# Schedule of the second half's relative-logit units among the first-pass logits in the attention phase's opening block

A Trainium2 kernel in raw Bass, reviewed for correctness before it was run.

## The reference

~~~python
import numpy as np
import jax
import jax.numpy as jnp
def _softmax(x, axis=-1):
    return jax.nn.softmax(x, axis=axis)
def _gelu(x):
    return jax.nn.gelu(x, approximate=True)
def _silu(x):
    return jax.nn.silu(x)
def _sigmoid(x):
    return jax.nn.sigmoid(x)
def _layernorm(x, axis=-1, eps=1e-5):
    m = jnp.mean(x, axis=axis, keepdims=True)
    v = jnp.var(x, axis=axis, keepdims=True)
    return (x - m) / jnp.sqrt(v + eps)
def _scatter_add(tgt, idx, src, axis=0):
    return tgt.at[idx].add(src)
def _segment_sum(src, seg, n):
    return jax.ops.segment_sum(src, seg, n)
kernel_name = 'mk_conv_attn_hybrid_d2_conv_nhwc256_8cb289'
def setup_inputs(seed: int = 0):
    np.random.seed(seed)
    _w = jnp.asarray
    def _rec_inputs():
        import jax
        import jax.numpy as jnp
        _gk = jax.random.key(seed)
        x = -0.0005207 + 1.001 * jax.random.normal(jax.random.fold_in(_gk, 1), (8, 32, 32, 256), jnp.float32)
        return x
    x = _rec_inputs()
    def _L0_conv_setup():
        import jax, jax.numpy as jnp
        import numpy as np
        from jax import lax
        NH = 8
        DK = 64
        DV = 64
        DKH = DK // NH
        DVH = DV // NH
        H = W = 32
        CIN = 256
        FILTERS = 256
        def rel_to_abs(x):
            B, N, L, _ = x.shape
            x = jnp.pad(x, ((0, 0), (0, 0), (0, 0), (0, 1)))
            flat = x.reshape(B, N, L * 2 * L)
            flat = jnp.pad(flat, ((0, 0), (0, 0), (0, L - 1)))
            final = flat.reshape(B, N, L + 1, 2 * L - 1)
            return final[:, :, :L, L - 1:]
        def rel_logits_1d(q, rel_k, h, w, perm):
            B = q.shape[0]
            rel = jnp.einsum('bnxyd,md->bnxym', q, rel_k)
            rel = rel.reshape(B, NH * h, w, 2 * w - 1)
            rel = rel_to_abs(rel)
            rel = rel.reshape(B, NH, h, w, w)[:, :, :, None]
            rel = jnp.broadcast_to(rel, (B, NH, h, h, w, w))
            rel = jnp.transpose(rel, perm)
            return rel.reshape(B, NH, h * w, h * w)
        key = jax.random.key(seed)
        ks = jax.random.split(key, 6)
        s = lambda fan_in: 1.0 / np.sqrt(fan_in)
        return {'x': jax.random.normal(ks[0], (8, H, W, CIN), jnp.float32), 'conv_w': jax.random.normal(ks[1], (3, 3, CIN, FILTERS - DV), jnp.float32) * s(9 * CIN), 'conv_b': jnp.zeros((FILTERS - DV,), jnp.float32), 'qkv_w': jax.random.normal(ks[2], (CIN, 2 * DK + DV), jnp.float32) * s(CIN), 'qkv_b': jnp.zeros((2 * DK + DV,), jnp.float32), 'attn_w': jax.random.normal(ks[3], (DV, DV), jnp.float32) * s(DV), 'attn_b': jnp.zeros((DV,), jnp.float32), 'key_rel_w': jax.random.normal(ks[4], (2 * W - 1, DKH), jnp.float32), 'key_rel_h': jax.random.normal(ks[5], (2 * H - 1, DKH), jnp.float32)}
    _L0_conv_all = _L0_conv_setup()
    _L0_conv_in = {k: v for k, v in _L0_conv_all.items() if k in ('conv_w', 'conv_b', 'qkv_w', 'qkv_b', 'attn_w', 'attn_b', 'key_rel_w', 'key_rel_h', )}
    del _L0_conv_all
    def _L1_attn_setup():
        import jax, jax.numpy as jnp
        import numpy as np
        B, S, D, U = (8, 2048, 256, 128)
        key = jax.random.key(seed)
        ks = jax.random.split(key, 5)
        inputs = jax.random.normal(ks[0], (B, S, D), dtype=jnp.float32)
        W_q = jax.random.normal(ks[1], (D, U), dtype=jnp.float32) * (1.0 / np.sqrt(D))
        W_k = jax.random.normal(ks[2], (D, U), dtype=jnp.float32) * (1.0 / np.sqrt(D))
        W_v = jax.random.normal(ks[3], (D, U), dtype=jnp.float32) * (1.0 / np.sqrt(D))
        W_o = jax.random.normal(ks[4], (U, D), dtype=jnp.float32) * (1.0 / np.sqrt(U))
        b_o = jnp.zeros((D,), dtype=jnp.float32)
        return {'inputs': inputs, 'W_q': W_q, 'W_k': W_k, 'W_v': W_v, 'W_o': W_o, 'b_o': b_o}
    _L1_attn_all = _L1_attn_setup()
    _L1_attn_in = {k: v for k, v in _L1_attn_all.items() if k in ('W_q', 'W_k', 'W_v', 'W_o', 'b_o', )}
    del _L1_attn_all
    def _L1_ffn_setup():
        import math
        import jax, jax.numpy as jnp
        import numpy as np
        CAPACITY_FACTOR = 1.25
        TOP_K = 2
        LN_EPS = 1e-05
        def _layer_norm(x, gamma, beta):
            mu = jnp.mean(x, axis=-1, keepdims=True)
            var = jnp.var(x, axis=-1, keepdims=True)
            return (x - mu) * jax.lax.rsqrt(var + LN_EPS) * gamma + beta
        key = jax.random.key(seed)
        ks = jax.random.split(key, 4)
        B, S, D, F, E = (8, 4096, 256, 512, 8)
        x = jax.random.normal(ks[0], (B, S, D), dtype=jnp.float32)
        Wr = jax.random.normal(ks[1], (D, E), dtype=jnp.float32) / np.sqrt(D)
        br = jnp.zeros((E,), jnp.float32)
        W1 = jax.random.normal(ks[2], (E, D, F), dtype=jnp.float32) / np.sqrt(D)
        b1 = jnp.zeros((E, F), jnp.float32)
        W2 = jax.random.normal(ks[3], (E, F, D), dtype=jnp.float32) / np.sqrt(F)
        b2 = jnp.zeros((E, D), jnp.float32)
        gamma = jnp.ones((D,), jnp.float32)
        beta = jnp.zeros((D,), jnp.float32)
        return {'x': x, 'Wr': Wr, 'br': br, 'W1': W1, 'b1': b1, 'W2': W2, 'b2': b2, 'gamma': gamma, 'beta': beta}
    _L1_ffn_all = _L1_ffn_setup()
    _L1_ffn_in = {k: v for k, v in _L1_ffn_all.items() if k in ('Wr', 'br', 'W1', 'b1', 'W2', 'b2', 'gamma', 'beta', )}
    del _L1_ffn_all
    return {
        "x": x,
        "L0_conv_conv_w": _L0_conv_in["conv_w"],
        "L0_conv_conv_b": _L0_conv_in["conv_b"],
        "L0_conv_qkv_w": _L0_conv_in["qkv_w"],
        "L0_conv_qkv_b": _L0_conv_in["qkv_b"],
        "L0_conv_attn_w": _L0_conv_in["attn_w"],
        "L0_conv_attn_b": _L0_conv_in["attn_b"],
        "L0_conv_key_rel_w": _L0_conv_in["key_rel_w"],
        "L0_conv_key_rel_h": _L0_conv_in["key_rel_h"],
        "L1_attn_W_q": _L1_attn_in["W_q"],
        "L1_attn_W_k": _L1_attn_in["W_k"],
        "L1_attn_W_v": _L1_attn_in["W_v"],
        "L1_attn_W_o": _L1_attn_in["W_o"],
        "L1_attn_b_o": _L1_attn_in["b_o"],
        "L1_ffn_Wr": _L1_ffn_in["Wr"],
        "L1_ffn_br": _L1_ffn_in["br"],
        "L1_ffn_W1": _L1_ffn_in["W1"],
        "L1_ffn_b1": _L1_ffn_in["b1"],
        "L1_ffn_W2": _L1_ffn_in["W2"],
        "L1_ffn_b2": _L1_ffn_in["b2"],
        "L1_ffn_gamma": _L1_ffn_in["gamma"],
        "L1_ffn_beta": _L1_ffn_in["beta"],
    }
def reference(x, L0_conv_conv_w, L0_conv_conv_b, L0_conv_qkv_w, L0_conv_qkv_b, L0_conv_attn_w, L0_conv_attn_b, L0_conv_key_rel_w, L0_conv_key_rel_h, L1_attn_W_q, L1_attn_W_k, L1_attn_W_v, L1_attn_W_o, L1_attn_b_o, L1_ffn_Wr, L1_ffn_br, L1_ffn_W1, L1_ffn_b1, L1_ffn_W2, L1_ffn_b2, L1_ffn_gamma, L1_ffn_beta):
    import jax
    import jax.numpy as jnp
    def _L0_conv_ref(x, conv_w, conv_b, qkv_w, qkv_b, attn_w, attn_b, key_rel_w, key_rel_h):
        import jax, jax.numpy as jnp
        import numpy as np
        from jax import lax
        NH = 8
        DK = 64
        DV = 64
        DKH = DK // NH
        DVH = DV // NH
        H = W = 32
        CIN = 256
        FILTERS = 256
        def rel_to_abs(x):
            B, N, L, _ = x.shape
            x = jnp.pad(x, ((0, 0), (0, 0), (0, 0), (0, 1)))
            flat = x.reshape(B, N, L * 2 * L)
            flat = jnp.pad(flat, ((0, 0), (0, 0), (0, L - 1)))
            final = flat.reshape(B, N, L + 1, 2 * L - 1)
            return final[:, :, :L, L - 1:]
        def rel_logits_1d(q, rel_k, h, w, perm):
            B = q.shape[0]
            rel = jnp.einsum('bnxyd,md->bnxym', q, rel_k)
            rel = rel.reshape(B, NH * h, w, 2 * w - 1)
            rel = rel_to_abs(rel)
            rel = rel.reshape(B, NH, h, w, w)[:, :, :, None]
            rel = jnp.broadcast_to(rel, (B, NH, h, h, w, w))
            rel = jnp.transpose(rel, perm)
            return rel.reshape(B, NH, h * w, h * w)
        B = x.shape[0]
        conv_out = lax.conv_general_dilated(x, conv_w, window_strides=(1, 1), padding='SAME', dimension_numbers=('NHWC', 'HWIO', 'NHWC')) + conv_b
        kqv = jnp.einsum('bhwc,co->bhwo', x, qkv_w) + qkv_b
        k = kqv[..., :DK]
        q = kqv[..., DK:2 * DK] * DKH ** (-0.5)
        v = kqv[..., 2 * DK:]
        def split_heads(t, d):
            return t.reshape(B, H, W, NH, d).transpose(0, 3, 1, 2, 4)
        qh = split_heads(q, DKH)
        kh = split_heads(k, DKH)
        vh = split_heads(v, DVH)
        qf = qh.reshape(B, NH, H * W, DKH)
        kf = kh.reshape(B, NH, H * W, DKH)
        vf = vh.reshape(B, NH, H * W, DVH)
        logits = jnp.einsum('bnid,bnjd->bnij', qf, kf)
        rel_w = rel_logits_1d(qh, key_rel_w, H, W, (0, 1, 2, 4, 3, 5))
        qh_t = qh.transpose(0, 1, 3, 2, 4)
        rel_h = rel_logits_1d(qh_t, key_rel_h, W, H, (0, 1, 4, 2, 5, 3))
        logits = logits + rel_w + rel_h
        weights = jax.nn.softmax(logits, axis=-1)
        attn = jnp.einsum('bnij,bnjd->bnid', weights, vf)
        attn = attn.reshape(B, NH, H, W, DVH).transpose(0, 2, 3, 1, 4).reshape(B, H, W, DV)
        attn = jnp.einsum('bhwc,co->bhwo', attn, attn_w) + attn_b
        return jnp.concatenate([conv_out, attn], axis=3)
    def _L1_attn_ref(inputs, W_q, W_k, W_v, W_o, b_o):
        import jax, jax.numpy as jnp
        import numpy as np
        B, S, D, U = (8, 2048, 256, 128)
        Q = jnp.einsum('bsd,du->bsu', inputs, W_q)
        K = jnp.einsum('bsd,du->bsu', inputs, W_k)
        V = jnp.einsum('bsd,du->bsu', inputs, W_v)
        scale = 1.0 / jnp.sqrt(jnp.asarray(U, dtype=inputs.dtype))
        attn = jnp.einsum('bqu,bku->bqk', Q, K) * scale
        w = jax.nn.softmax(attn, axis=-1)
        out = jnp.einsum('bqk,bku->bqu', w, V)
        return jnp.einsum('bsu,ud->bsd', out, W_o) + b_o + inputs
    def _L1_ffn_ref(x, Wr, br, W1, b1, W2, b2, gamma, beta):
        import math
        import jax, jax.numpy as jnp
        import numpy as np
        CAPACITY_FACTOR = 1.25
        TOP_K = 2
        LN_EPS = 1e-05
        def _layer_norm(x, gamma, beta):
            mu = jnp.mean(x, axis=-1, keepdims=True)
            var = jnp.var(x, axis=-1, keepdims=True)
            return (x - mu) * jax.lax.rsqrt(var + LN_EPS) * gamma + beta
        B, S, D = x.shape
        E = Wr.shape[1]
        N = B * S
        K = TOP_K
        logits = jnp.mean(x, axis=1) @ Wr + br
        routing_weights = jax.nn.softmax(logits, axis=-1)
        capacity = float(math.ceil(N * CAPACITY_FACTOR / E))
        expected_loads = routing_weights.sum(axis=0) * (N / B)
        scale = jnp.where(expected_loads > capacity, capacity / expected_loads, 1.0)
        routing_weights = jax.nn.softmax(routing_weights * scale, axis=-1)
        rw_tok = jnp.broadcast_to(routing_weights[:, None, :], (B, S, E)).reshape(N, E)
        top_w, top_i = jax.lax.top_k(rw_tok, K)
        top_w = jax.nn.softmax(top_w, axis=-1)
        xf = x.reshape(N, D)
        h = jax.nn.gelu(jnp.einsum('nd,edf->enf', xf, W1) + b1[:, None, :], approximate=False)
        y = jnp.einsum('enf,efd->end', h, W2) + b2[:, None, :]
        w_dense = jnp.zeros((N, E), x.dtype).at[jnp.arange(N)[:, None], top_i].add(top_w)
        out = jnp.einsum('ne,end->nd', w_dense, y).reshape(B, S, D)
        out = _layer_norm(out + x, gamma, beta)
        return out
    def _gn(v, G=32, eps=1e-5):
        B_, H_, W_, C_ = v.shape
        g = v.reshape(B_, H_, W_, G, C_ // G)
        m = jnp.mean(g, axis=(1, 2, 4), keepdims=True)
        s = jnp.var(g, axis=(1, 2, 4), keepdims=True)
        return ((g - m) / jnp.sqrt(s + eps)).reshape(v.shape)
    def _ln_c(v, eps=1e-6):
        m = jnp.mean(v, axis=-1, keepdims=True)
        s = jnp.var(v, axis=-1, keepdims=True)
        return (v - m) / jnp.sqrt(s + eps)
    def _ln_t(v, eps=1e-5):
        m = jnp.mean(v, axis=-1, keepdims=True)
        s = jnp.var(v, axis=-1, keepdims=True)
        return (v - m) / jnp.sqrt(s + eps)
    def _to_tokens(v):
        B_, H_, W_, C_ = v.shape
        return v.reshape(B_, H_ * W_, C_)
    def _from_tokens(t, like):
        return t.reshape(like.shape)
    x = x + _L0_conv_ref(_gn(x), L0_conv_conv_w, L0_conv_conv_b, L0_conv_qkv_w, L0_conv_qkv_b, L0_conv_attn_w, L0_conv_attn_b, L0_conv_key_rel_w, L0_conv_key_rel_h)
    t = _to_tokens(x)
    t = t + _L1_attn_ref(_ln_t(t), L1_attn_W_q, L1_attn_W_k, L1_attn_W_v, L1_attn_W_o, L1_attn_b_o)
    t = t + _L1_ffn_ref(_ln_t(t), L1_ffn_Wr, L1_ffn_br, L1_ffn_W1, L1_ffn_b1, L1_ffn_W2, L1_ffn_b2, L1_ffn_gamma, L1_ffn_beta)
    x = _from_tokens(t, x)
    return x
_drawn_inputs = setup_inputs
def setup_inputs(seed=0):
    import zlib
    import numpy as np
    out = dict(_drawn_inputs(seed))
    spreads = {'L0_conv_conv_b': (0.0, 0.1),
     'L0_conv_qkv_b': (0.0, 0.1),
     'L0_conv_attn_b': (0.0, 0.1),
     'L1_attn_b_o': (0.0, 0.1),
     'L1_ffn_br': (0.0, 0.1),
     'L1_ffn_b1': (0.0, 0.562),
     'L1_ffn_b2': (0.0, 0.434),
     'L1_ffn_gamma': (1.0, 0.2),
     'L1_ffn_beta': (0.0, 0.274)}
    factors = {}
    for name, (base, spread) in spreads.items():
        noise = np.random.default_rng([zlib.crc32(name.encode()), seed]).standard_normal(out[name].shape)
        drawn = base * np.exp(spread * noise) if base else spread * noise
        out[name] = jnp.asarray(drawn.astype(out[name].dtype))
    for name, factor in factors.items():
        out[name] = (out[name] * factor).astype(out[name].dtype)
    return out
~~~

## The kernel before

This version passed the check below.

Parts that the change does not touch are left out, as marked.

~~~python
import concourse.bass as bass
from concourse import mybir
from contextlib import ExitStack
f32 = mybir.dt.float32
f32r = mybir.dt.float32r
ALU = mybir.AluOpType
ACT = mybir.ActivationFunctionType
AX = mybir.AxisListType
P = 128
B, H, W, C = 8, 32, 32, 256
TOK = H * W
TT = TOK // P
KC = C // P
NH, DH = 8, 8
DK = NH * DH
CONV_OUT = C - DK
TAPS = 9
HP, WP = H + 2, W + 2
HALF = TOK // 2
GROUPS = 2
HG = NH // GROUPS
REL = 2 * W - 1
GN_SIZE = 8
U = 128
E, F, TOPK = 8, 512, 2
FC = F // P
FIRST = B // 2
# ... lines 28 to 43 left out
def conv_phase(nc, x, conv_w, conv_b, qkv_w, qkv_b, rel_w, rel_h, q_all, bd_hi, bd_lo, hl, rel_stored, mixT_d, kq_d, rel_d, va_d):
    with ExitStack() as ctx:
        sb = lambda name, shape, dt=f32: ctx.enter_context(nc.sbuf_tensor(name, shape, dt))
        sem = lambda name: ctx.enter_context(nc.semaphore(name))
# ... lines 48 to 86 left out
        acc = [ctx.enter_context(nc.psum_tensor(f"c_acc{i}", [P, HALF], f32)) for i in range(4)]
        wide = [ctx.enter_context(nc.psum_tensor(f"c_wide{i}", [P, TOK], f32)) for i in range(2)]
# ... lines 89 to 102 left out
        UNITS = [("kq", 0), ("conv0", 0), ("kq", 1), ("conv0", 1), ("v", 0), ("conv1", 0), ("v", 1), ("conv1", 1)]
        UNITS_REL = UNITS[:5] + [("rel", 0), ("rel", 1), UNITS[5], ("rel", 2), ("rel", 3), UNITS[6], ("rel", 4), ("rel", 5),
                                 UNITS[7], ("rel", 6), ("rel", 7)]
        RU = len(UNITS_REL) - len(UNITS)
        later = lambda b: isinstance(b, int) and b >= FIRST
        units = lambda b: UNITS_REL if later(b) else UNITS
        before = lambda b: FIRST * len(UNITS) + (b - FIRST) * len(UNITS_REL) if later(b) else b * len(UNITS)
        done = lambda b, what, t: before(b) + units(b).index((what, t)) + 1
        bank = lambda b, what, t: units(b).index((what, t)) % 4
        read = lambda b, what, t: before(b) // 4 + units(b).index((what, t)) // 4 + 2
        KQ_DMAS = 4 * GROUPS
# ... lines 114 to 128 left out
        with nc.Block() as block:
# ... lines 130 to 378 left out
                    dve.drain()
                    low(*split)
                clear(1)
                relative_keys()
                all_images(dve, image)
            @block.tensor
            def _(pe):
                def turn(p, first=False):
                    pe.wait_ge(x_loaded, p * 16 + 16)
                    for c in range(KC):
                        if c == 1 and not first:
                            pe.wait_ge(va_ready, p)
                        for t in range(TT):
                            m = nc.tensor.transpose(wide[c][:, t * P:(t + 1) * P], xtok[:, t, c * P:(c + 1) * P], ident[:])
                        m.then_inc(x_turned, 1)
                def group_mean(p):
                    pe.wait_ge(stats_ready, p + 1)
                    nc.tensor.matmul(wide[0][:, 0:2 * KC], gavg[:], cms[:].rearrange("p s c -> p (s c)"),
                                     start=True, stop=True).then_inc(gmean_ready, 1)
                def group_dev(p):
                    pe.wait_ge(dev_ready, p + 1)
                    nc.tensor.matmul(wide[1][:, 0:KC], gavg[:], dev[:], start=True, stop=True).then_inc(gdev_ready, 1)
                all_taps = [(t // 3, t % 3, t) for t in range(TAPS)]
                centre = [(1, 1, None)]
                HI, LO = y_hi, y_lo
                parts = {"kq": (((wkq_hi, HI), (wkq_hi, LO), (wkq_lo, HI)), centre),
                         "conv0": (((w0_hi, HI), (w0_hi, LO), (w0_lo, HI)), all_taps),
                         "v": (((wv_hl, HI), (wv_hl, LO)), centre),
                         "conv1": (((w1_hl, HI), (w1_hl, LO)), all_taps)}
                weights_split = {"kq": (w_split, 1), "conv0": (w0_split, KC), "v": (w_split, 2), "conv1": (w_split, 3)}
                def relative(b, n, u):
                    wh, g = (b - FIRST) % 2, (b - FIRST) // 2
                    pe.wait_ge(q_ready, FIRST + 1)
                    pe.wait_ge(bd_ready, 2 * GROUPS)
                    for j in range(4):
                        i = 4 * n + j
                        q = q_all[:, 0:FIRST, i::W] if wh == 0 else q_all[:, 0:FIRST, i * W:(i + 1) * W]
                        for k, bdp in enumerate((bd_hi, bd_lo)):
                            m = nc.tensor.matmul(rel_bank(u)[:, j], bdp[:, wh, g, HG * (W - 1 - i):HG * (2 * W - 1 - i)], q,
                                                 start=k == 0, stop=k == 1, skip_group_check=True)
                    m.then_inc(unit_done, 1)
                def unit(b, s, what, t):
                    u = bank(b, what, t)
                    pe.wait_ge(unit_read[u], read(b, what, t) - 1)
                    if what == "rel":
                        relative(b, t, u)
                        return
                    pe.wait_ge(*weights_split[what])
                    pairs, taps = parts[what]
                    n, total = 0, len(pairs) * KC * len(taps)
                    rows = t * (H // 2)
                    for k in range(KC):
                        for dy, dx, tap in taps:
                            for wt, y in pairs:
                                m = nc.tensor.matmul(image_rows(acc[u][:]), wt[:, k, :] if tap is None else wt[:, k, tap, :],
                                                     y[s][:, k, rows + dy:rows + dy + H // 2, dx:dx + W],
                                                     start=n == 0, stop=n == total - 1)
                                n += 1
                    m.then_inc(unit_done, 1)
                def image(b, s, prefetch):
                    pe.wait_ge(y_ready, b * KC + KC)
                    for what, t in units(b):
                        unit(b, s, what, t)
                        if prefetch and (what, t) == ("kq", 0):
                            turn(b + 1)
                        if prefetch and (what, t) == ("conv0", 0):
                            group_mean(b + 1)
                        if prefetch and (what, t) == ("conv0", 1):
                            group_dev(b + 1)
                    pe.wait_ge(unit_read[bank(b, "v", 1)], read(b, "v", 1))
                    if prefetch:
                        pe.wait_ge(gvar_ready, b + 2)
                    for t in range(TT):
                        m = nc.tensor.matmul(wide[1][:, t * DK:(t + 1) * DK], vT[:, t * P:(t + 1) * P], fold[:],
                                             start=True, stop=True)
                    m.then_inc(va_turned, 1)
                for free in unit_read:
                    pe.sem_inc(free, 1)
                pe.sem_inc(va_turned, 1)
                pe.wait_ge(consts, 2)
                turn(0, first=True)
                group_mean(0)
                group_dev(0)
                all_images(pe, image)
def attention_phase(nc, q_all, bd_hi, bd_lo, shared, first_stored, kq_d, rel_d, va_d, att_d):
    NG = B * GROUPS
    BUFS = 3
    ROW_W, ROW_H = (0, W), (2 * W, 2 * W + H // 2)
    ROW_Q = 2 * W + H
    ROW_M = ROW_Q + 3 * DH
    with ExitStack() as ctx:
        sb = lambda name, shape, dt=f32: ctx.enter_context(nc.sbuf_tensor(name, shape, dt))
        sem = lambda name: ctx.enter_context(nc.semaphore(name))
        ident = sb("a_ident", [P, P])
        ones_hot = sb("a_ones_hot", [P, HALF])
        qf = [sb(f"a_qf{i}", [P, HG, 2, TOK], f32r) for i in range(BUFS - 1)]
        qf.append(q_all[:].rearrange("p (h a) n -> p h a n", a=2))
        kf = [sb(f"a_kf{i}", [P, HG, TOK], f32r) for i in range(BUFS - 1)]
        nmax = sb("a_nmax", [P, HG, TT])
        mrow = sb("a_mrow", [2 * TT, HG // 2, P], f32r)
        sm = [ctx.enter_context(nc.psum_tensor(f"a_sm{i}", [P, TOK], f32)) for i in range(2)]
        made = sem("a_made")
        built = [sem(f"a_built{i}") for i in range(BUFS)]
        loaded = [sem(f"a_loaded{i}") for i in range(BUFS)]
        max_loaded = [sem(f"a_max_loaded{h}") for h in range(HG)]
        rel_done, rel_hi, rel_lo = sem("a_rel_done"), sem("a_rel_hi"), sem("a_rel_lo")
        sm_done, sm_read = sem("a_sm_done"), sem("a_sm_read")
        st_done, exp_done, pv_done = sem("a_st_done"), sem("a_exp_done"), sem("a_pv_done")
        out_ready, out_stored = sem("a_out_s"), sem("a_out_stored")
        LOADS = 4 + 4 + 6 + 3 + 1
        AHEAD = TT // 2
        def first_pass_units(whole):
            units, step = [], 0
            for d, h, t in [(0, h, t) for h in range(HG) for t in range(TT)][AHEAD:] + [(1, 0, t) for t in range(AHEAD) if whole]:
                if t == 0 and h % 2 == 0:
                    units.append((step, "turn", 0, (h - 1) % HG, 0))
                units.append((step, "logits", d, h, t))
                step += 1
            return units if whole else units + [(step, "turn", 0, HG - 1, 0)]
        first_pass_of = {whole: first_pass_units(whole) for whole in (True, False)}
        NU = len(first_pass_of[True])
        unit_at = {whole: {unit[1:]: k for k, unit in enumerate(units)} for whole, units in first_pass_of.items()}
        units_before = lambda n: AHEAD + n * NU
        STEPS = TT * HG
        NS = 2 * STEPS
        def all_groups(eng, period):
            steps = (NG - 3) // BUFS
            period(0, 0, True, True)
            with eng.Fori(1, (steps - 1) * BUFS + 2, BUFS) as n:
                for i in range(BUFS):
                    period(n + i, (1 + i) % BUFS, True, True)
            for n in range(1 + steps * BUFS, NG):
                period(n, n % BUFS, n < NG - 1, n + 2 < NG)
        both_halves = ones_hot[:].rearrange("p (a n) -> p a n", a=1).to_broadcast([P, 2, HALF])
        def load_queries(sp, n, j):
            kq_g = kq_d.rearrange("b g a k (h d) n -> (b g) a k d h n", d=DH)[n]
            rel_g = rel_d.rearrange("b g w a (j h) n -> (b g) w a j h n", h=HG)[n]
            for part in range(2):
                for half in range(2):
                    dst = bits(qf[j][:])
                    r = ROW_W[part]
                    sp.dma_start(dst[r:r + W, :, half, :], rel_g[0, part]).then_inc(loaded[j], 16)
                    r = ROW_H[part]
                    sp.dma_start(dst[r:r + H // 2, :, half, :], rel_g[1, part, half * H // 2:(half + 1) * H // 2]
                                 ).then_inc(loaded[j], 16)
            for row, qpart in enumerate((0, 0, 1)):
                r = ROW_Q + DH * row
                for half in range(2):
                    sp.dma_start(bits(qf[j][:])[r:r + DH, :, half, :], kq_g[qpart, 1]).then_inc(loaded[j], 16)
        def load_keys(sp, n, j):
            kq_g = kq_d.rearrange("b g a k (h d) n -> (b g) a k d h n", d=DH)[n]
            for row, kpart in enumerate((0, 1, 0)):
                r = ROW_Q + DH * row
                sp.dma_start(bits(kf[j][:])[r:r + DH], kq_g[kpart, 0]).then_inc(loaded[j], 16)
        def maxima(sp, n, j, whole):
            for h in range(HG):
                for half in range(2):
                    if half == 0:
                        sp.wait_ge(sm_read, units_before(n) + unit_at[whole]["turn", 0, h | 1, 0] + 1)
                    sp.dma_start(bits(qf[j][:])[ROW_M:ROW_M + 1, h, half, :].rearrange("a (t p) -> a t p", p=P),
                                 bits(mrow[h % 2 * TT:(h % 2 + 1) * TT, h // 2, :])).then_inc(max_loaded[h], 16)
        def logits_max(dve, before, k, h, t):
            dve.wait_ge(sm_done, before + k + 1)
            nc.vector.tensor_reduce(nmax[:, h, t:t + 1], sm[k % 2][:], axis=AX.X, op=ALU.max, negate=True).then_inc(sm_read, 1)
        def first_pass_maxima(dve, n, whole, only=None):
            for k, (step, what, d, h, t) in enumerate(first_pass_of[whole]):
                if only not in (None, step):
                    continue
                if what == "logits":
                    logits_max(dve, units_before(n), k, h, t)
                else:
                    dve.wait_ge(sm_done, units_before(n) + k + 1)
                    if not (isinstance(n, int) and n == 0):
                        for head in (h - 1, h):
                            dve.wait_ge(max_loaded[head], n * 32)
                    nc.vector.tensor_copy(mrow[:, h // 2, :], sm[k % 2][0:2 * TT, 0:P]).then_inc(sm_read, 1)
        def logits(pe, j, before, k, h, t, half):
            if half == 0 and not (isinstance(before, int) and before + k < 2):
                pe.wait_ge(sm_read, before + k - 1)
            cols = slice(half * HALF, (half + 1) * HALF)
            m = nc.tensor.matmul(sm[k % 2][:, cols], qf[j][0:ROW_M, h, half, t * P:(t + 1) * P],
                                 kf[j][0:ROW_M, h, cols], start=True, stop=True)
            if half == 1:
                m.then_inc(sm_done, 1)
        def first_pass(pe, n, j, whole, s, half, va_after=0):
            for k, (step, what, d, h, t) in enumerate(first_pass_of[whole]):
                if step == s and what == "logits":
                    if d == 1 and t == half == 0:
                        pe.wait_ge(loaded[(j + 1) % BUFS], times_loaded(n + 1, (j + 1) % BUFS) - va_after)
                    logits(pe, (j + d) % BUFS, units_before(n), k, h, t, half)
                elif step == s and half == 0:
                    pe.wait_ge(sm_read, units_before(n) + k - 1)
                    pe.wait_ge(sm_read, units_before(n) + unit_at[whole]["logits", 0, h, TT - 1] + 1)
                    nc.tensor.transpose(sm[k % 2][0:2 * TT, 0:P], nmax[:, h - 1:h + 1, :].rearrange("p h t -> p (h t)"), ident[:]).then_inc(sm_done, 1)
        def times_loaded(n, j):
            return (n - j + BUFS) * (16 * LOADS // BUFS)
        LAST = B - FIRST
        RELS = [(wh, g) for g in range(GROUPS) for wh in range(2)]
        RU = W // 4
        BANKS = 4
        LOAD_UNITS = 9
        rels = [("rel", r, n) for r in range(len(RELS)) for n in range(RU)]
        passes = [("logits", 0, t) for t in range(AHEAD)] + [("pass", s, None) for s in range(STEPS)]
        order = rels[:LOAD_UNITS]
        for i in range(max(len(rels) - LOAD_UNITS, len(passes))):
            order += passes[i:i + 1] + rels[LOAD_UNITS + i:LOAD_UNITS + i + 1]
        rel_stored = [sem(f"a_rel_stored{r}") for r in range(len(RELS))]
        def rel_target(buf, wh, n):
            if wh == 0:
                return buf.rearrange("p b (y x) -> p x b y", x=W)[:, 4 * n:4 * n + 4]
            return buf.rearrange("p b (y x) -> p y b x", x=W)[:, 4 * n:4 * n + 4]
        with (nc.sbuf_tensor("a_hl", [P, 2, LAST, TOK], f32r) as own_hl, nc.psum_tensor("a_rel0", [P, 4, LAST, W], f32) as r0,
              nc.psum_tensor("a_rel1", [P, 4, LAST, W], f32) as r1, nc.psum_tensor("a_rel2", [P, 4, LAST, W], f32) as r2,
              nc.psum_tensor("a_rel3", [P, 4, LAST, W], f32) as r3, nc.Block() as block):
            rel_ps = r0, r1, r2, r3
            hl = own_hl, shared
            @block.sync
            def _(sp):
                load_queries(sp, 0, 0)
                sp.wait_ge(built[0], 1)
                load_keys(sp, 0, 0)
                sp.wait_ge(first_stored, 32 * len(RELS))
                load_queries(sp, 1, 1)
                sp.wait_ge(built[1], 1)
                load_keys(sp, 1, 1)
                for r, (wh, g) in enumerate(RELS):
                    sp.wait_ge(rel_lo, RU * (r + 1))
                    for part in range(2):
                        sp.dma_start(rel_d[FIRST:B, g, wh, part].rearrange("b p n -> p b n"), bits(hl[r % 2][:, part])).then_inc(rel_stored[r], 16)
                maxima(sp, 0, 0, True)
                for stored in rel_stored:
                    sp.wait_ge(stored, 32)
            @block.gpsimd
            def _(pool):
                nc.gpsimd.memset(ones_hot[:], 0.0)
                pool.drain()
                xs, ys = [[0, H // 2], [-1, W]], [[-1, H // 2], [0, W]]
                for base, pattern in ((ROW_W[0], xs), (ROW_W[1], xs), (ROW_H[0], ys), (ROW_H[1], ys), (ROW_M, [[0, HALF]])):
                    nc.gpsimd.affine_select(out=ones_hot[:], in_=ones_hot[:], compare_op=ALU.not_equal, fill=1.0, base=-base,
                                            pattern=pattern, channel_multiplier=1)
                    pool.drain()
                nc.gpsimd.sem_inc(made, 1)
                make_identity(nc, pool, ident[:], made)
            @block.scalar
            def _(act):
                for r, (wh, g) in enumerate(RELS):
                    if r == 1:
                        act.wait_ge(made, 1)
                        for h in range(HG):
                            last = nc.scalar.activation(kf[1][:, h].rearrange("p (a n) -> p a n", a=2), both_halves, ACT.Copy)
                        last.then_inc(built[1], 1)
                        act.wait_ge(first_stored, 32 * len(RELS))
                    elif r:
                        act.wait_ge(rel_stored[r - 2], 32)
                    for n in range(RU):
                        act.wait_ge(rel_done, r * RU + n + 1)
                        nc.scalar.activation(rel_target(hl[r % 2][:, 0], wh, n), rel_ps[n % BANKS][:], ACT.Copy).then_inc(rel_hi, 1)
            @block.vector
            def _(dve):
                dve.wait_ge(made, 1)
                for h in range(HG):
                    last = nc.vector.tensor_copy(kf[0][:, h].rearrange("p (a n) -> p a n", a=2), both_halves)
                last.then_inc(built[0], 1)
                for what, i, n in order:
                    if what == "rel":
                        dve.wait_ge(rel_hi, i * RU + n + 1)
                        wh = RELS[i][0]
                        nc.vector.tensor_tensor(rel_target(hl[i % 2][:, 1], wh, n), rel_ps[n % BANKS][:],
                                                rel_target(bits(hl[i % 2][:, 0]), wh, n), ALU.subtract).then_inc(rel_lo, 1)
                    elif what == "logits":
                        logits_max(dve, 0, n, 0, n)
                    else:
                        first_pass_maxima(dve, 0, True, i)
            @block.tensor
            def _(pe):
                for what, i, n in order:
                    if what == "rel":
                        if i * RU + n >= BANKS:
                            pe.wait_ge(rel_lo, i * RU + n + 1 - BANKS)
                        wh, g = RELS[i]
                        for j in range(4):
                            c = 4 * n + j
                            q = q_all[:, FIRST:B, c::W] if wh == 0 else q_all[:, FIRST:B, c * W:(c + 1) * W]
                            for k, bdp in enumerate((bd_hi, bd_lo)):
                                m = nc.tensor.matmul(rel_ps[n % BANKS][:, j], bdp[:, wh, g, HG * (W - 1 - c):HG * (2 * W - 1 - c)], q,
                                                     start=k == 0, stop=k == 1, skip_group_check=True)
                        m.then_inc(rel_done, 1)
                        continue
                    if what == "logits" and n == 0:
                        pe.wait_ge(made, 2)
                        pe.wait_ge(loaded[0], 16 * (LOADS - 1))
                    for half in range(2):
                        if what == "logits":
                            logits(pe, 0, 0, n, 0, n, half)
                        else:
                            first_pass(pe, 0, 0, True, i, half, va_after=16)
        kf.append(sb(f"a_kf{BUFS - 1}", [P, HG, TOK], f32r))
        va = [sb(f"a_va{i}", [P, TT, HG, 32]) for i in range(BUFS)]
        probs = bits(shared[:])
        out = sb("a_out", [P, TOK])
        st = [ctx.enter_context(nc.psum_tensor(f"a_st{i}", [P, HALF], f32)) for i in range(2)]
        pv = ctx.enter_context(nc.psum_tensor("a_pv", [P, TOK], f32))
        with nc.Block() as block:
            @block.sync
            def _(sp):
                def load(n, j):
                    if not (isinstance(n, int) and n < BUFS):
                        sp.wait_ge(pv_done, n * 2 * TT - 4 * TT + 4)
                    load_queries(sp, n, j)
                    load_v(n, j)
                    if isinstance(n, int) and n == BUFS - 1:
                        sp.wait_ge(built[j], 16)
                    load_keys(sp, n, j)
                def load_v(n, j):
                    sp.dma_start(va[j][:].rearrange("p t h c -> p (t h c)"), va_d.rearrange("b g p c -> (b g) p c")[n]).then_inc(loaded[j], 16)
                def period(n, j, more, ahead):
                    if ahead:
                        load(n + 2, (j + 2) % BUFS)
                    if not (isinstance(n, int) and n == 0):
                        store(n - 1)
                    if more:
                        maxima(sp, n + 1, (j + 1) % BUFS, ahead)
                def store(n):
                    sp.wait_ge(out_ready, n * 2 + 4)
                    sp.dma_start(att_d.rearrange("b g p n -> (b g) p n")[n], out[:]).then_inc(out_stored, 16)
                sp.sem_inc(out_stored, 16)
                for n in range(BUFS - 1):
                    load_v(n, n)
                sp.dma_start(bits(kf[BUFS - 1][:]).rearrange("p h (a n) -> p (h a) n", a=2),
                             ones_hot[:].rearrange("p (a n) -> p a n", a=1).to_broadcast([P, 2 * HG, HALF])).then_inc(built[BUFS - 1], 16)
                all_groups(sp, period)
                store(NG - 1)
                sp.wait_ge(out_stored, 16 * (NG + 1))
            @block.scalar
            def _(act):
                def copy_out(n, half):
                    cols = slice(half * HALF, (half + 1) * HALF)
                    act.wait_ge(pv_done, n * 2 * TT + 2 * TT + 3 + half)
                    if half == 0:
                        act.wait_ge(out_stored, n * 16 + 16)
                    nc.scalar.activation(out[:, cols], pv[:, cols], ACT.Copy).then_inc(out_ready, 1)
                def period(n, j, more, ahead):
                    for u in range(NS):
                        t, h, half = u // (2 * HG), u // 2 % HG, u % 2
                        act.wait_ge(st_done, n * NS + u + 1)
                        if h == half == 0:
                            act.wait_ge(pv_done, n * 2 * TT + 2 * t + 2)
                        nc.scalar.activation(probs[:, t % 2, h, half * HALF:(half + 1) * HALF], st[half][:], ACT.Exp
                                             ).then_inc(exp_done, 1)
                        if u in (3, 7) and not (isinstance(n, int) and n == 0):
                            copy_out(n - 1, u // 4)
                all_groups(act, period)
                for half in range(2):
                    copy_out(NG - 1, half)
            @block.vector
            def _(dve):
                def period(n, j, more, ahead):
                    if more:
                        first_pass_maxima(dve, n + 1, ahead)
                all_groups(dve, period)
            @block.tensor
            def _(pe):
                def scores(n, j, s, half):
                    t, h = s // HG, s % HG
                    pe.wait_ge(exp_done, n * NS + 2 * s + half + 1)
                    if t == half == 0:
                        pe.wait_ge(max_loaded[h], n * 32 + 32)
                    nc.tensor.matmul(st[half][:], kf[j][0:ROW_M + 1, h, t * P:(t + 1) * P],
                                     qf[j][0:ROW_M + 1, h, 2 * t // TT, half * HALF:(half + 1) * HALF],
                                     start=True, stop=True).then_inc(st_done, 1)
                def weighted(n, j, t, half):
                    if half == 0:
                        pe.wait_ge(exp_done, n * NS + 2 * HG * (t + 1) + 2)
                    if t == half == 0:
                        pe.wait_ge(loaded[j], times_loaded(n, j))
                    if t == 0:
                        pe.wait_ge(out_ready, n * 2 + half + 1)
                    cols = slice(half * HALF, (half + 1) * HALF)
                    for h in range(HG):
                        m = nc.tensor.matmul(pv[32 * h:32 * h + 32, cols], va[j][:, t, h, :], probs[:, t % 2, h, cols],
                                             start=t == 0, stop=t == TT - 1, skip_group_check=True)
                    m.then_inc(pv_done, 1)
                def period(n, j, more, ahead):
                    for s in range(0, STEPS, 2):
                        t, h = s // HG, s % HG
                        for half in range(2):
                            scores(n, j, s, half)
                        if t:
                            weighted(n, j, t - 1, h // 2)
                        elif not (isinstance(n, int) and n == 0):
                            weighted(n - 1, (j - 1) % BUFS, TT - 1, h // 2)
                        for half in range(2):
                            scores(n, j, s + 1, half)
                        if more:
                            for step in (s, s + 1):
                                for half in range(2):
                                    first_pass(pe, n + 1, (j + 1) % BUFS, ahead, step, half)
                pe.sem_inc(exp_done, 2)
                pe.sem_inc(pv_done, 4)
                pe.sem_inc(out_ready, 2)
                all_groups(pe, period)
                for half in range(2):
                    weighted(NG - 1, (NG - 1) % BUFS, TT - 1, half)
def self_attention_phase(nc, x, attn_w, attn_b, w_q, w_k, w_v, w_o, b_o, mixT_d, att_d, rsum_d, t_d, vT_d, vsum_d):
    with ExitStack() as ctx:
        sb = lambda name, shape, dt=f32: ctx.enter_context(nc.sbuf_tensor(name, shape, dt))
        ps = lambda name, n: ctx.enter_context(nc.psum_tensor(name, [P, n], f32))
        sem = lambda name: ctx.enter_context(nc.semaphore(name))
        QT = TT // 2
# ... lines 788 to 837 left out
        A_STEPS = [("mix", 0), ("mix", 1), ("mix", 2), ("mix", 3), ("ut", 0), ("ut", 1), ("v", 0), ("vt", 0),
                   ("ut", 2), ("ut", 3), ("v", 1), ("vt", 1)]
        B_STEPS = [("proj", 0), ("proj", 1), ("q", 0), ("k", 0), ("q", 1), ("k", 1)]
        HI_STEPS = B_STEPS[2:]
        C_STEPS = [("out", 0), ("out", 1), ("out", 2), ("turn", 0), ("turn", 1), ("out", 3), ("turn", 2), ("turn", 3)]
        PAIRS = TT // 2
        NA, NB, NCS = len(A_STEPS), len(B_STEPS), len(C_STEPS)
# ... lines 845 to 847 left out
        W_OF = {"q": 0, "k": 1, "v": 2}
        SCALE = U ** -0.5
        BETWEEN = [
# ... lines 851 to 858 left out
        FRONT = [("proj", 0), ("proj", 1), ("mix", 0), ("mix", 1), ("mix", 2), ("var", 0), ("mix", 3), ("apply", 0), ("var", 1),
# ... lines 860 to 881 left out
        with nc.Block() as block:
# ... lines 883 to 1071 left out
            def _(dve):
# ... lines 1073 to 1084 left out
                def run(steps):
                    for what, k, n, s in steps:
                        if what == "scores":
                            dve.wait_ge(s_done, n * TT + k + 1)
                            nc.vector.tensor_reduce(nmax[:, k:k + 1], s_ps[:], axis=AX.X, op=ALU.max, negate=True).then_inc(max_ready, 1)
                        elif what == "values":
                            dve.wait_ge(exp_done, n * TT + (k + 1) * 2 + 1)
# ... lines 1092 to 1117 left out
                        elif what in ("q", "k"):
                            dve.wait_ge(bhi_ready, n * len(HI_STEPS) + HI_STEPS.index((what, k)) + 1)
                            hi, lo = (q_hi, q_lo) if what == "q" else (k_hi, k_lo)
                            nc.vector.scalar_tensor_tensor(lo[s][:, half(k)], b_ps[:], SCALE if what == "q" else 1.0,
# ... lines 1122 to 1230 left out
def router_phase(nc, w_r, b_r, vsum_d, wts_d, idx_d):
    CAPACITY = float(-(-B * TOK * 5 // (4 * E)))
    with ExitStack() as ctx:
        sb = lambda name, shape, dt=f32: ctx.enter_context(nc.sbuf_tensor(name, shape, dt))
        sem = lambda name: ctx.enter_context(nc.semaphore(name))
# ... lines 1236 to 1244 left out
        logits = ctx.enter_context(nc.psum_tensor("r2_logits", [B, E], f32))
        loads = ctx.enter_context(nc.psum_tensor("r2_loads", [B, E], f32))
# ... lines 1247 to 1249 left out
        with nc.Block() as block:
# ... lines 1251 to 1266 left out
            def _(dve):
                def softmax(out, in_, i):
                    nc.vector.tensor_reduce(nmax[:], in_, axis=AX.X, op=ALU.max, negate=True).then_inc(max_ready, 1)
                    dve.wait_ge(exp_ready, i + 1)
                    nc.vector.reciprocal(total[:], total[:])
# ... lines 1272 to 1290 left out
                dve.drain()
                nc.vector.max(best[:], rw[:])
                dve.drain()
                nc.vector.max_index(idx[:], best[:], rw[:])
# ... lines 1295 to 1304 left out
def expert_phase(nc, w1, b1, w2, b2, gamma, beta, t_d, vT_d, wts_d, idx_d, out):
    with ExitStack() as ctx:
        sb = lambda name, shape, dt=f32: ctx.enter_context(nc.sbuf_tensor(name, shape, dt))
        ps = lambda name, n: ctx.enter_context(nc.psum_tensor(name, [P, n], f32))
        sem = lambda name: ctx.enter_context(nc.semaphore(name))
        HT = TT // 2
        UNITS = 2 * TOPK * FC
        LATE = 3
        NW = 2 * TOPK
        HB = 4
# ... lines 1315 to 1584 left out
_INS = ["x"] + ["L0_conv_" + n for n in ("conv_w", "conv_b", "qkv_w", "qkv_b", "attn_w", "attn_b", "key_rel_w", "key_rel_h")] + \
    ["L1_attn_" + n for n in ("W_q", "W_k", "W_v", "W_o", "b_o")] + \
    ["L1_ffn_" + n for n in ("Wr", "br", "W1", "b1", "W2", "b2", "gamma", "beta")]
def build(nc, a, out):
    def scratch(name, shape, dt=f32):
        return nc.dram_tensor(name, shape, dt, kind="Internal").ap()
# ... lines 1591 to 1600 left out
    with (nc.sbuf_tensor("shared", [P, 2, FIRST, TOK], f32r) as shared,
          nc.sbuf_tensor("q_all", [P, B, TOK], f32r) as q_all,
          nc.sbuf_tensor("bd_hi", [P, 2, GROUPS, REL * HG], f32r) as bd_hi,
          nc.sbuf_tensor("bd_lo", [P, 2, GROUPS, REL * HG], f32r) as bd_lo,
          nc.semaphore("rel_first_stored") as first_stored):
# ... lines 1606 to 1613 left out
def kernel(**inputs):
# ... lines 1615 to 1619 left out
    for name in _INS:
        arrays["in_" + name] = _np.ascontiguousarray(inputs[name])
        args[name] = nc.dram_tensor("in_" + name, arrays["in_" + name].shape, f32, kind="ExternalInput").ap()
    out = nc.dram_tensor("out_0", (B, H, W, C), f32, kind="ExternalOutput").ap()
# ... lines 1624 to 1627 left out
~~~

## The change

The opening block of `attention_phase` computes relative-position products for the last four images while the first group's row maxima are being found. The change puts more of those products (13 instead of 9) in front, where the tensor engine would otherwise wait for the first group's queries and keys. The rest are then spread thinner, one after every second first-pass step instead of one after each, so that the scalar and vector engines keep up with evacuating the PSUM banks. PE and DVE both walk the same list `order`, so they stay in step.

~~~diff
--- before.py
+++ after.py
@@ -575,14 +575,14 @@
         LAST = B - FIRST
         RELS = [(wh, g) for g in range(GROUPS) for wh in range(2)]
         RU = W // 4
         BANKS = 4
-        LOAD_UNITS = 9
+        LOAD_UNITS = 13
         rels = [("rel", r, n) for r in range(len(RELS)) for n in range(RU)]
         passes = [("logits", 0, t) for t in range(AHEAD)] + [("pass", s, None) for s in range(STEPS)]
         order = rels[:LOAD_UNITS]
-        for i in range(max(len(rels) - LOAD_UNITS, len(passes))):
-            order += passes[i:i + 1] + rels[LOAD_UNITS + i:LOAD_UNITS + i + 1]
+        for i in range(len(passes)):
+            order += passes[i:i + 1] + rels[LOAD_UNITS + i // 2:LOAD_UNITS + i // 2 + 1] * (i % 2)
         rel_stored = [sem(f"a_rel_stored{r}") for r in range(len(RELS))]
         def rel_target(buf, wh, n):
             if wh == 0:
                 return buf.rearrange("p b (y x) -> p x b y", x=W)[:, 4 * n:4 * n + 4]
~~~

## The check

The check is the build for the chip, then a run in the instruction-level simulator with its race detector on. The run must end, and the outputs must be finite and agree with the reference within bounds. The ways it can end:

A. it passes
B. a data race: two accesses to the same memory (SBUF, PSUM or DRAM) that nothing orders, a PSUM bank conflict among them
C. a semaphore race: a wait that different increments can meet, or an increment or clear that is not ordered with a wait and can change what the wait sees
D. deadlock or hang: instructions wait on each other for ever, whether the build finds the cycle, the simulator stops, or the run times out
E. NaN or inf turns up in an output or on the way
F. wrong values: finite, but they differ from the reference by more than the check allows
G. a read of memory that was never written or still holds another tile's data, or an access out of bounds
H. the build refuses the kernel: no space, an operand or instruction that the hardware rules do not allow, or a check of the builder such as low-precision accumulation
I. the chip stops the program with an error

## The review, before the run

**Sizes.** `TT` = 1024/128 = 8, `HG` = 4 and `AHEAD` = 4, so `STEPS = TT * HG` = 32. `passes` therefore holds 4 + 32 = 36 entries. `RELS` has 4 entries and `RU = W // 4` = 8, so `rels` holds 32 units, indexed 0 to 31.

**Coverage of `order` (least trusted).** The old loop ran `range(max(len(rels) - LOAD_UNITS, len(passes)))` and appended one unit per trip. It had 36 trips for 23 remaining units, so every unit was placed.

The new code places `rels[:13]`, units 0 to 12, and leaves 19. The loop runs `for i in range(len(passes))`, and the factor `* (i % 2)` keeps the slice only for odd `i`. Odd values of `i` in 0..35 are 1, 3, ..., 35, which is 18 values. The index `LOAD_UNITS + i // 2` runs from 13 to 13 + 17 = 30. Thus 13 + 18 = 31 units are placed, and `rels[31]`, which is `("rel", 3, 7)`, never enters `order`. No line after the loop appends the remainder.

**Who counts on unit 31.** PE and DVE take their units from `order`, but ACT and SP do not.
- ACT loops over all `RELS` and `range(RU)`. Its last trip is `act.wait_ge(rel_done, r * RU + n + 1)` with r = 3, n = 7, so it waits for 32. PE increments `rel_done` once per unit in `order`, 31 in all. ACT never passes this wait.
- SP waits `sp.wait_ge(rel_lo, RU * (r + 1))`, which is 32 at r = 3. DVE increments `rel_lo` 31 times. SP never stores the last set and never reaches `maxima(sp, 0, 0, True)`.

No other instruction shown in this block increments either semaphore. PE and DVE finish their lists and wait at the end of the block for engines that cannot arrive. Missing values in `rel_d` would also be a fault, but nothing runs far enough to read them.

**Other suspicions, closed.**
- Passes: all 36 are still emitted in their old relative order, so `units_before`, `sm_done` and `sm_read` are unchanged.
- `rel_ps` banks: each is [P, 4, 4, 32] fp32, 512 values or one bank. PE waits `rel_lo, i * RU + n + 1 - BANKS` before reuse. DVE reads after `rel_hi`, hence after ACT. `sm` takes 4 banks and `rel_ps` 4, 8 in all as before.
- `hl` reuse: ACT waits `rel_stored[r - 2]` at 32 for r ≥ 2, and at r = 1 waits `first_stored` before writing into `shared`. DVE follows through `rel_hi`.
- A larger prefix could create a cycle: units 8 to 12 need ACT past its r = 1 preamble. That needs only `made` and `first_stored`, neither of which depends on PE passes here. SP needs `built[0]`, set by DVE before its first unit, and `built[1]`, set in that preamble. No cycle.
- Unit 16 now follows pass entry 7. ACT waits there for `rel_stored[0]`; SP needs `rel_lo` at 8 plus buffer 1 loads, which end without any pass completing.
- `loaded[1]` at step 28: `times_loaded(1, 1) - 16` = 288 - 16 = 272 = 17 × 16, matching 14 query DMAs and 3 key DMAs.
- In group 0, the "turn" units skip the `max_loaded` wait, so DVE does not depend on the blocked SP.
- Shapes, dtypes and operands are untouched, and the slice with a zero multiplier is valid Python, so the change itself gives the builder nothing to refuse.

The arithmetic above leaves ACT and SP one increment short.

Chances: A 1%, B 1%, C 0.5%, D 96%, E 0.2%, F 0.5%, G 0.5%, H 0.2%, I 0.1%.

Forecast: D

## The result

The version deadlocked.

~~~text
DeadlockException: Deadlock detected!
simulate(): machine quiescent with 6 timeline(s) still parked — deadlock:
  core 0 I-3069: parked on SemWait { wait: SyncWait { sync_type: semaphore, id: 151, ant_name: Some("a_rel_lo"), wait_mode: sem_ge_imm, wait_value: Some(32), wait_reg: None }, receive_overhead_ns: 0 }
  core 0 I-3190: parked on SemWait { wait: SyncWait { sync_type: semaphore, id: 149, ant_name: Some("a_rel_done"), wait_mode: sem_ge_imm, wait_value: Some(32), wait_reg: None }, receive_overhead_ns: 8 }
  core 0 I-3730: parked on DeviceAcquire { device: Engine { engine: Activation, component: WAIT_STAGE }, role: OTHER, parts: DeviceParts { mask: 65535, mode: 0 } }
  core 0 I-3736: parked on SemWait { wait: SyncWait { sync_type: semaphore, id: 97, ant_name: Some("barrier_Pool_Activation_PE_DVE_SP_release"), wait_mode: sem_ge_imm, wait_value: Some(1), wait_reg: None }, receive_overhead_ns: 12 }
  core 0 I-3738: parked on SemWait { wait: SyncWait { sync_type: semaphore, id: 97, ant_name: Some("barrier_Pool_Activation_PE_DVE_SP_release"), wait_mode: sem_ge_imm, wait_value: Some(1), wait_reg: None }, receive_overhead_ns: 11 }
  core 0 I-3742: parked on SemWait { wait: SyncWait { sync_type: semaphore, id: 96, ant_name: Some("barrier_Pool_Activation_PE_DVE_SP_gather"), wait_mode: sem_ge_imm, wait_value: Some(4), wait_reg: None }, receive_overhead_ns: 8 }
  The program has branches, so an instruction said to be still to come may never run.
  Core 0: ACT is stuck at I-3190 (Activation, kernel.py:635): a_rel_done (Sem149) is 31 and must be >= 32. Everything found on this core that adds to it has run; PE I-3727 (Matmult, kernel.py:663) is the last in program order.
  Core 0: SP is stuck at I-3069 (DMACopy, kernel.py:607): a_rel_lo (Sem151) is 31 and must be >= 32. Everything found on this core that adds to it has run; DVE I-3335 (TensorTensor, kernel.py:646) is the last in program order.
  Core 0: PE is stuck at I-3736 (EventSemaphore, just after kernel.py:663): barrier_Pool_Activation_PE_DVE_SP_release (Sem97) is 0 and must be >= 1. PL I-3743 (EventSemaphore) would add 4, but comes 1 instruction after I-3742, where PL is stuck; 4 more instructions would add to it.
  Core 0: DVE is stuck at I-3738 (EventSemaphore, just before kernel.py:542): barrier_Pool_Activation_PE_DVE_SP_release (Sem97) is 0 and must be >= 1. PL I-3743 (EventSemaphore) would add 4, but comes 1 instruction after I-3742, where PL is stuck; 4 more instructions would add to it.
[cut]
~~~

## The repair

A later version passed the same check. Against the failing version:

~~~diff
--- before.py
+++ after.py
@@ -570,24 +570,24 @@
                     pe.wait_ge(sm_read, units_before(n) + k - 1)
                     pe.wait_ge(sm_read, units_before(n) + unit_at[whole]["logits", 0, h, TT - 1] + 1)
                     nc.tensor.transpose(sm[k % 2][0:2 * TT, 0:P], nmax[:, h - 1:h + 1, :].rearrange("p h t -> p (h t)"), ident[:]).then_inc(sm_done, 1)
         def times_loaded(n, j):
             return (n - j + BUFS) * (16 * LOADS // BUFS)
         LAST = B - FIRST
         RELS = [(wh, g) for g in range(GROUPS) for wh in range(2)]
         RU = W // 4
         BANKS = 4
-        LOAD_UNITS = 13
+        LOAD_UNITS, STORE_UNITS = 13, 8
         rels = [("rel", r, n) for r in range(len(RELS)) for n in range(RU)]
         passes = [("logits", 0, t) for t in range(AHEAD)] + [("pass", s, None) for s in range(STEPS)]
-        order = rels[:LOAD_UNITS]
-        for i in range(len(passes)):
-            order += passes[i:i + 1] + rels[LOAD_UNITS + i // 2:LOAD_UNITS + i // 2 + 1] * (i % 2)
+        rest = rels[LOAD_UNITS:]
+        spread = [(i, p) for i, p in enumerate(passes)] + [(i * (len(passes) - STORE_UNITS) / len(rest), p) for i, p in enumerate(rest)]
+        order = rels[:LOAD_UNITS] + [p for _, p in sorted(spread, key=lambda at: at[0])]
         rel_stored = [sem(f"a_rel_stored{r}") for r in range(len(RELS))]
         def rel_target(buf, wh, n):
             if wh == 0:
                 return buf.rearrange("p b (y x) -> p x b y", x=W)[:, 4 * n:4 * n + 4]
             return buf.rearrange("p b (y x) -> p y b x", x=W)[:, 4 * n:4 * n + 4]
         with (nc.sbuf_tensor("a_hl", [P, 2, LAST, TOK], f32r) as own_hl, nc.psum_tensor("a_rel0", [P, 4, LAST, W], f32) as r0,
               nc.psum_tensor("a_rel1", [P, 4, LAST, W], f32) as r1, nc.psum_tensor("a_rel2", [P, 4, LAST, W], f32) as r2,
               nc.psum_tensor("a_rel3", [P, 4, LAST, W], f32) as r3, nc.Block() as block):
             rel_ps = r0, r1, r2, r3
~~~

## Why

**The fault.** These two lines place the units that remain after the prefix:

`for i in range(len(passes)):`
`order += passes[i:i + 1] + rels[LOAD_UNITS + i // 2:LOAD_UNITS + i // 2 + 1] * (i % 2)`

`passes` has 4 + 32 = 36 entries and `rels` has 4 × 8 = 32. With `LOAD_UNITS = 13`, the prefix `rels[:LOAD_UNITS]` holds units 0 to 12 and leaves 19. The factor `(i % 2)` keeps a unit only for odd `i`, and 0..35 contains 18 odd values. The last one, `i = 35`, places index 13 + 17 = 30. `rels[31]`, that is `("rel", 3, 7)`, is in no trip.

The old loop was bounded by `max(len(rels) - LOAD_UNITS, len(passes))` and placed one unit per trip, so it could not run out of trips. The new bound, `len(passes)`, is the same 36 here (the old `max` would also give 36 with `LOAD_UNITS = 13`). The unit is lost because the new body places one only on every second trip, and 18 such trips are too few for 19 units.

**How the message comes about.** PE and DVE take their units from `order`. PE adds 1 to `rel_done` per unit and DVE adds 1 to `rel_lo` per unit, so both end at 31. ACT and SP do not use `order`. ACT loops over `RELS` and `range(RU)`, and SP stores once per entry of `RELS`.

In code order the SP section comes first, then ACT, DVE and PE.
- ACT's last trip, r = 3 and n = 7, waits for `r * RU + n + 1` = 32 on `rel_done`. The tool says "a_rel_done (Sem149) is 31 and must be >= 32". The last instruction that adds to it, PE I-3727, has already run.
- SP at r = 3 waits for `RU * (r + 1)` = 32 on `rel_lo`. The tool gives 31 against 32, and the last adder, DVE I-3335, has run.

So these two waits are not part of a cycle. Each lacks an increment that no instruction makes: "Everything found on this core that adds to it has run". The other named engines are consequences. PE and DVE have left their lists and wait on the barrier's release. PL is stuck at I-3742, before the instruction that would add to that release. The gather count it needs is 4, which fits four other engines of which ACT and SP have not arrived. That last reading is an inference from the barrier's name and value.

**The repair.** `rest = rels[LOAD_UNITS:]` and the list `spread`, which enumerates all of `passes` and all of `rest`, remove the fault. Each of the 19 units receives a sort position, and `sorted` drops nothing, so `order` holds 32 units and 36 passes. Both semaphores can then reach 32. This is a cure, because the missing products are now computed.

The positions are `i * 28 / 19`, rising with `i`, so the units stay in order. The last sits at 18 × 28 / 19 ≈ 26.5, between pass entries 26 and 27. The only tie is at position 0, where the stable sort keeps the pass first.

`LOAD_UNITS` stays at 13, so the longer prefix alone was not the fault. `STORE_UNITS = 8` only moves the units after the first of `rest` earlier among the passes. Any value that kept every unit in the list would give the same counts.

A smaller repair would be to append what the loop leaves over, or to set `LOAD_UNITS = 14`, which leaves exactly 18 units for 18 odd trips. Neither was run.

**Not settled.** The tool text is cut, and the role of I-3730, parked on the Activation wait stage, is not explained. What `rel_d` would have held without the unit was never reached.

## On a chip

The same program would hang on a chip, because ACT and SP would wait for a value of 32 that only 31 increments feed. This rests on the counts in the code and on the Trainium skill's "Debugging Trainium Hangs", which names unsatisfiable semaphore waits as a cause of kernel hangs. No chip run is shown.

## The review in hindsight

The review was right in letter and in mechanism. The deciding step was to count `order` from both ends: "13 + 18 = 31 units are placed, and `rels[31]`, which is `("rel", 3, 7)`, never enters `order`." It then asked which engines take their count from elsewhere, and found ACT's and SP's waits for 32. The tool reports exactly those two semaphores at 31.

It also predicted that PE and DVE would finish and stop at the end of the block, which the barrier lines confirm. The side checks on `loaded[1]`, the PSUM banks and the longer prefix agree with a run that got as far as the last unit. No real flaw shows in the argument.

## What to carry to other kernels

When a list that drives some engines is built by interleaving two lists, compute how many entries of each survive, with the actual lengths and the parity of the trip count. Then compare that total with the trip counts of every engine that waits on those entries but loops over its own range. A Python slice multiplied by zero on some trips, or a loop bounded by only one of the lists, can drop work without any error. Here one missing unit left the two waits for the full count one increment short.
